# A change to a kernel

A Trainium2 kernel in raw Bass. Each change is traced through the code before it is run; then its result is given, and at the end why.

## The inputs

From the reference program:

~~~python
kernel_name = 'mk_seq_preln_d1_jaxref_r4_40e712'
~~~

The reference program's inputs, by name, type and shape:

~~~text
L0_attn_x: float32 [8, 512, 256]
L0_attn_ln1_w: float32 [256]
L0_attn_ln1_b: float32 [256]
L0_attn_q_w: float32 [64, 256]
L0_attn_q_b: float32 [64]
L0_attn_k_w: float32 [64, 256]
L0_attn_k_b: float32 [64]
L0_attn_v_w: float32 [256, 256]
L0_attn_v_b: float32 [256]
L0_attn_o_w: float32 [256, 256]
L0_attn_o_b: float32 [256]
L0_attn_ln2_w: float32 [256]
L0_attn_ln2_b: float32 [256]
L0_attn_f1_w: float32 [1024, 256]
L0_attn_f1_b: float32 [1024]
L0_attn_f2_w: float32 [256, 1024]
L0_attn_f2_b: float32 [256]
L0_ffn_W_fc: float32 [1024, 256]
L0_ffn_ln_w: float32 [1024]
L0_ffn_ln_b: float32 [1024]
L0_ffn_W_proj: float32 [256, 1024]
~~~

## The kernel

This version passes the check below. Parts that the changes do not touch are left out, as marked.

~~~python
from contextlib import ExitStack
import concourse.bass as bass
from concourse import mybir
F32 = mybir.dt.float32
F32R = mybir.dt.float32r
ALU = mybir.AluOpType
ACT = mybir.ActivationFunctionType
AXX = mybir.AxisListType.X
P = 128
LN_EPS = 1e-5
ATTN_EPS = 1e-6
ABSMEAN_EPS = 1e-6
def later(g, n):
    return not isinstance(g, int) or g >= n
def build(nc, x, ln1_w, ln1_b, q_w, q_b, k_w, k_b, v_w, v_b, o_w, o_b, ln2_w, ln2_b, f1_w, f1_b,
          f2_w, f2_b, fc_w, ln3_w, ln3_b, pj_w, out):
    G, N, D = x.shape
    FQ = q_w.shape[0]
    H = f1_w.shape[0]
    T = N // P
# ... lines 21 to 28 left out
    with ExitStack() as ctx:
        def sb(name, shape, dt=F32):
            return ctx.enter_context(nc.sbuf_tensor(name, shape, dt))
# ... lines 32 to 63 left out
        xa = sb("xa", [P, T, D])
# ... lines 65 to 82 left out
        hr = [sb("h_hi", [P, 3, N], F32R), sb("h_lo", [P, 3, N], F32R)]
        h3 = sb("h3", [P, KH, N])
        sums = sb("sums", [P, 5, N])
        sq, hsum, sqsum = sums[:, 0:2], sums[:, 2], sums[:, 3]
        gr = [sb("g_hi", [P, 2, N], F32R), sb("g_lo", [P, 2, N], F32R)]
        bn = [sb(f"bn{n}", [P, T, 6]) for n in range(3)]
        mv = [sb(f"mv{n}", [P, T, 2]) for n in range(3)]
# ... lines 90 to 95 stand in the diff
        qk_raw = hring[:, 0, 0:D]
        wv_raw = hring[:, 1, :].rearrange("p (k d) -> p k d", k=KD)
        wo_raw = hring[:, 2, :].rearrange("p (k d) -> p k d", k=KD)
        woT = v32
        vec_rows, late_rows = z[0:5, 0, 0:P], z[0:26, 1, 0:P]
# ... lines 101 to 110 left out
        names = """x_loaded rows_loaded late_rows_loaded ln1b_loaded ln2b_loaded ob_loaded qk_raw_loaded
            v_raw_loaded f1_raw_loaded f2_raw_loaded fc_raw_loaded pj_raw_loaded consts_memset consts_ready
            vec_t vec_ready late_vec_t late_vec_ready dots_done bias_done vb_wide_ready qkT_done
            wqk_hi_ready wqk_ready woT_done woT_ready wvo_done wvo_hi_ready wvo_ready bvo_done bvo_ready
            f1T_done wf1_hi_ready f2T_done wf2_hi_ready abs_summed abs_tot_done theta_ready fc_low fc_tern
            pj_low pj_tern fcT_done wfc_ready pjT_done wpj_ready ln3_hi_ready ln3_lo_ready f1_scaled
            f1_summed wf1_staged wf2_staged w_lo_ready cpj_done rows_ready select_ready rows_spread
            cpj_ready v_ones_ready ln1_bn ln1_mv ln1_ve ln1_rs u_ready tu_done u_hi u_lo qk_done qk_minmax
# ... lines 119 to 125 stand in the diff
        s = {n: sem(n) for n in names}
        block = ctx.enter_context(nc.Block())
        def steps(engine, first, step, last):
            first()
            step(1)
# ... lines 131 to 135 left out
        def groups(i):
            g = [i + 1, i, i - 1, i - 2]
            if not isinstance(i, int):
                return g
            return [n if 0 <= n < G else None for n in g]
        def is_step(i, n):
            return isinstance(i, int) and i == n
# ... lines 143 to 146 left out
        def following(i):
            return i + 2 if not isinstance(i, int) or i + 2 < G else None
        @block.sync
        def _(sp):
            def load_rows(rows, column, done):
                for src, c in rows:
                    n = src.shape[0] // P
                    sp.dma_start(column[c:c + n, :], src.rearrange("(r p) -> r p", p=P)).then_inc(s[done], 16)
            def load_wide(dst, src, done):
                sp.dma_start(dst, src.rearrange("(r d) -> r d", r=1).to_broadcast([P, D])).then_inc(s[done], 16)
# ... lines 157 to 173 left out
            def load_x(g):
                offset = sp.snap(g * (N * D)) if not isinstance(g, int) else g * N * D
                if not isinstance(g, int):
                    n1_count, xpb_count = sp.snap(4 * g), sp.snap(g + 0)
                sp.wait_ge(s["n1_ready"], 4 * g if isinstance(g, int) else n1_count)
                sp.wait_ge(s["xpb_ready"], g if isinstance(g, int) else xpb_count)
                sp.dma_start(x_sb[:], group_rows(x_flat, offset)).then_inc(s["x_loaded"], 16)
            def store(g):
                offset = sp.snap(g * (N * D)) if not isinstance(g, int) else g * N * D
# ... lines 183 to 202 left out
        def _(pe):
# ... lines 204 to 207 left out
            def flip(src, banks, k):
                for t in range(T):
                    mm = pe.transpose(banks[:, t * P:(t + 1) * P], src[:, t, k * P:(k + 1) * P], ident[:])
# ... lines 211 to 241 left out
            def prep_f1(n):
                k, half = n // 2, n % 2
                b = bank[("f0", "f1")[half]]
                if n == 0:
                    pe.wait_ge(s["f1_raw_loaded"], 16)
                    pe.wait_ge(s["late_vec_ready"], 1)
                if n >= 2:
                    pe.wait_ge(s["wf1_staged"], n - 1)
                for m in range(4):
                    mm = pe.transpose(b[:, m * P:(m + 1) * P], f1_raw[:, 4 * half + m, k * P:(k + 1) * P], ident[:])
                mm.then_inc(s["f1T_done"], 1)
            def prep_f2(n):
                b = bank[("y0", "y1")[n % 2]]
                if n == 0:
                    pe.wait_ge(s["f2_raw_loaded"], 16)
                    pe.wait_ge(s["woT_ready"], 1)
                if n == 1:
                    pe.wait_ge(s["wvo_ready"], 1)
                if n >= 2:
                    pe.wait_ge(s["wf2_staged"], n - 1)
                for q in range(4):
                    k, e = 2 * n + q // 2, q % 2
                    mm = pe.transpose(b[:, q * P:(q + 1) * P], f2_raw[:, e, k * P:(k + 1) * P], ident[:])
                mm.then_inc(s["f2T_done"], 1)
            def prep_theta():
                pe.wait_ge(s["abs_summed"], 8)
                pe.wait_ge(s["z2_lo"], 2)
                pe.matmul(bank["p1"][:, 0:8], mean_w[:], abs_sum[:], start=True, stop=True).then_inc(s["abs_tot_done"], 1)
            def prep_fc(n):
                k, half = n // 2, n % 2
                b = bank[("p0", "p1")[half]]
                if n == 0:
                    pe.wait_ge(s["fc_tern"], 1)
                    pe.wait_ge(s["xa_ready"], 4)
# ... lines 276 to 294 left out
            def prep_cpj(k):
                if k == 0:
# ... lines 297 to 299 left out
                    pe.wait_ge(s["xa_ready"], 4)
# ... lines 301 to 309 left out
            def tu(g, k, pj):
# ... lines 311 to 313 left out
                if k == 0 and later(g, 1):
                    pe.wait_ge(s["z2_lo"], 2 * (g - 1) + 1)
# ... lines 316 to 320 left out
            def qk_proj(g):
                if g is None:
                    return
                pe.wait_ge(s["u_lo"], 2 * g + 2)
# ... lines 325 to 331 left out
            def v_proj(g, half, fc):
# ... lines 333 to 336 left out
                if fc is not None:
                    pe.wait_ge(s["z3_lo"], 2 * fc + half + 1)
# ... lines 339 to 363 left out
            def attend(g, t, pj):
# ... lines 365 to 381 left out
                elif t == 0:
                    pe.wait_ge(s["xa_ready"], 4 * (g - 1) + 4)
                elif t == 1:
                    pe.wait_ge(s["z2_lo"], 2 * (g - 1) + 2)
                elif t == 3:
                    pe.wait_ge(s["xa_ready"], 4 * g + 1)
# ... lines 388 to 392 left out
            def tz2(g, k):
                if g is None:
                    return
                pe.wait_ge(s["z2_ready"], 4 * g + 4)
                pe.wait_ge(s["xa_ready"], 4 * g + (3 if k == 0 else 2))
                flip(z, bank[("x", "p1")[k]], k).then_inc(s["tz2_done"], 1)
            def f1(g, m):
                if g is None:
                    return
                if m == 0:
                    pe.wait_ge(s["z2_lo"], 2 * g + 2)
                    pe.wait_ge(s["z2_hi"], 2 * g + 2)
# ... lines 405 to 407 left out
                if later(g, 1) or m >= 2:
                    pe.wait_ge(s["h_gelu"], 8 * g + m - 1)
# ... lines 410 to 413 left out
            def f2(g, k):
                if g is None:
                    return
                if k == 0:
                    if later(g, 1):
                        pe.wait_ge(s["y_ready"], 2 * (g - 1) + 2)
# ... lines 420 to 422 left out
                pe.wait_ge(s["h_lo_odd" if k % 2 else "h_lo_even"], 4 * g + k // 2 + 1)
                pe.wait_ge(s["h_hi_ready"], 8 * g + k + 1)
# ... lines 425 to 428 left out
                mm.then_inc(s["f2_step"], 1)
            def tz3(g, k, at, pj):
                if g is None:
                    return
                pe.wait_ge(s["z3_ready"], 4 * g + 4)
                if at is not None and k == 0:
                    pe.wait_ge(s["qk_minmax"], 2 * at + 2)
                elif at is not None:
                    pe.wait_ge(s["u_lo"], 2 * at + 2)
                elif k == 0 and later(g, G - 1):
                    pe.wait_ge(s["z3_lo"], 2 * (g - 1) + 1)
                elif k == 0:
                    pe.wait_ge(s["z2_lo"], 2 * (g + 1) + 1)
                else:
                    pe.wait_ge(s["h3_gelu"], 8 * pj + 8)
                flip(z, bank[("x", "c")[k]], k).then_inc(s["tz3_done"], 1)
            def fc_up(g, m, at, pj):
                if g is None:
                    return
                if m == 0:
                    pe.wait_ge(s["z3_lo"], 2 * g + 2)
                    pe.wait_ge(s["z3_hi"], 2 * g + 2)
# ... lines 451 to 454 left out
                if is_step(g, G - 1):
                    if m in (1, 2):
                        pe.wait_ge(s["h_gelu"], 8 * g + m + 6)
# ... lines 458 to 469 left out
            def proj(g, k, ml):
                if g is None:
                    return
                if k == 0:
                    if isinstance(g, int) and g == 0:
                        pe.wait_ge(s["wpj_ready"], 4)
                    if ml is not None:
                        pe.wait_ge(s["xa_ready"], 4 * ml + 4)
                        pe.wait_ge(s["z2_lo"], 2 * ml + 2)
# ... lines 479 to 489 left out
            def moment(g, n, fc):
                if g is None:
                    return
                if n == 0:
# ... lines 494 to 496 left out
                    elif is_step(g, G - 2):
                        pe.wait_ge(s["hsum_step"], 7 * g + 7)
                        pe.wait_ge(s["z3_lo"], 2 * fc + 1)
                    else:
                        pe.wait_ge(s["hsum_step"], 7 * g + 7)
                        pe.wait_ge(s["h3_gelu"], 8 * fc + 1)
                if n == T:
                    pe.wait_ge(s["sqsum_step"], 7 * g + 7)
                src, t, column = (hsum, n, T + n) if n < T else (sqsum, n - T, n - T)
# ... lines 506 to 519 left out
            def step(i):
                at, ml, fc, pj = groups(i)
                tu(at, 0, pj); tu(at, 1, pj); f1(ml, 0); proj(pj, 0, ml); f1(ml, 1); qk_proj(at); f1(ml, 2)
                f1(ml, 3); proj(pj, 1, ml); f2(ml, 0); tz3(fc, 0, at, pj); tz3(fc, 1, at, pj); f2(ml, 1)
                proj(pj, 2, ml); v_proj(at, 0, fc); proj(pj, 3, ml); f1(ml, 4); v_proj(at, 1, fc); f1(ml, 5)
                scores(at, 0); f1(ml, 6); f2(ml, 2); fc_up(fc, 0, at, pj); proj(pj, 4, ml); moment(pj, 0, fc)
                proj(pj, 5, ml); moment(pj, 1, fc); moment(pj, 2, fc); scores(at, 1); moment(pj, 3, fc)
                moment(pj, 4, fc); moment(pj, 5, fc); proj(pj, 6, ml); moment(pj, 6, fc); proj(pj, 7, ml)
                moment(pj, 7, fc); f2(ml, 3); f1(ml, 7); fc_up(fc, 1, at, pj); f2(ml, 4); fc_up(fc, 2, at, pj)
                attend(at, 0, pj); attend(at, 1, pj); fc_up(fc, 3, at, pj); attend(at, 2, pj)
                fc_up(fc, 4, at, pj); attend(at, 3, pj); fc_up(fc, 5, at, pj); f2(ml, 5); fc_up(fc, 6, at, pj)
                f2(ml, 6); fc_up(fc, 7, at, pj); tz2(at, 0); tz2(at, 1); f2(ml, 7)
# ... lines 532 to 557 left out
        def _(act):
# ... lines 559 to 561 left out
            def prep_wqk():
                act.wait_ge(s["qkT_done"], 1)
                act.wait_ge(s["vec_ready"], 1)
                for k in range(KD):
                    act.activation(wqk[0][:, k, :], bank["p1"][:, k * P:(k + 1) * P], ACT.Copy,
                                   scale=ln1w_c[:, k:k + 1]).then_inc(s["wqk_hi_ready"], 1)
            def prep_wvo():
                act.wait_ge(s["wvo_done"], 1)
                act.wait_ge(s["vec_ready"], 1)
                for k in range(KD):
                    act.activation(wvo[0][:, k, :], bank["y1"][:, k * D:(k + 1) * D], ACT.Copy,
                                   scale=ln1w_c[:, k:k + 1]).then_inc(s["wvo_hi_ready"], 1)
# ... lines 574 to 576 left out
            def stage(b, n, scale, staged):
# ... lines 578 to 582 left out
                act.activation(hring[:, n % 3, :], b[:], ACT.Copy, scale=scale).then_inc(s[staged], 1)
            def prep_f1(n):
                k, half = n // 2, n % 2
                act.wait_ge(s["f1T_done"], n + 1)
                if n == 0:
                    act.wait_ge(s["late_vec_ready"], 1)
                act.activation(wf1[0][:, k, half * 512:(half + 1) * 512], bank[("f0", "f1")[half]][:], ACT.Copy,
                               scale=ln2w_c[:, k:k + 1]).then_inc(s["wf1_hi_ready"], 1)
                stage(bank[("f0", "f1")[half]], n, ln2w_c[:, k:k + 1], "wf1_staged")
            def prep_f2(n):
                act.wait_ge(s["f2T_done"], n + 1)
                act.activation(wf2[0][:, 2 * n:2 * n + 2, :].rearrange("p k d -> p (k d)"),
                               bank[("y0", "y1")[n % 2]][:], ACT.Copy).then_inc(s["wf2_hi_ready"], 1)
                stage(bank[("y0", "y1")[n % 2]], 4 + n, 1.0, "wf2_staged")
            def prep_f1_bias():
                act.wait_ge(s["f1_scaled"], 1)
                for m in range(KH):
                    act.activation(f1_raw[:, m, :], f1_raw[:, m, :], ACT.Copy,
                                   accum_out=dots[:, m:m + 1]).then_inc(s["f1_summed"], 1)
            def prep_abs(n):
                if n == 0:
                    act.wait_ge(s["fc_raw_loaded"], 16)
                if n == 4:
                    act.wait_ge(s["pj_raw_loaded"], 16)
                if n:
                    act.wait_ge(s["abs_summed"], n)
                act.activation(abs_out[:], h3[:, n, :], ACT.Abs,
                               accum_out=abs_sum[:, n:n + 1]).then_inc(s["abs_summed"], 1)
# ... lines 611 to 642 left out
            def qk_h(g):
                if g is None:
                    return
                act.wait_ge(s["qk_ready"], g + 1)
                if later(g, 1):
                    act.wait_ge(s["s_done"], 3 * (g - 1) + 3)
                act.activation(q_stack[0:FQ, :], qk[0:FQ, :], ACT.Copy).then_inc(s["qk_hi_ready"], 1)
                act.activation(k_stack[FQ:P, :], qk[FQ:P, :], ACT.Copy).then_inc(s["qk_hi_ready"], 1)
                act.activation(k_stack[0:FQ, :], qk[FQ:P, :], ACT.Copy).then_inc(s["qk_hi_ready"], 1)
# ... lines 652 to 658 left out
            def a_off(g, j):
                if g is None:
                    return
                if j == 0 and later(g, 1):
                    act.wait_ge(s["av_done"], 4 * (g - 1) + 4)
                w = N - (j + 1) * P
                act.wait_ge(s["a_hi_diag"], 4 * g + (j + 1 if j < 2 else 4))
# ... lines 666 to 671 stand in the diff
                if k == 0 and later(g, 1):
                    act.wait_ge(s["f1_done"], 8 * (g - 1) + 8)
                act.wait_ge(s["tz2_done"], 2 * g + k + 1)
                act.activation(z2T[0][:, k, :], bank[("x", "p1")[k]][:], ACT.Copy).then_inc(s["z2_hi"], 1)
            def gelu(g, m):
                if g is None:
                    return
                act.wait_ge(s["f1_done"], 8 * g + m + 1)
                if m >= 3:
                    act.wait_ge(s["h_lo_odd" if (m - 3) % 2 else "h_lo_even"], 4 * g + (m - 3) // 2 + 1)
                elif later(g, 1):
                    act.wait_ge(s["h_lo_odd"], 4 * g)
                    act.wait_ge(s["h_lo_even"], 4 * g)
                if m == 0 and isinstance(g, int) and g == 0:
                    act.wait_ge(s["bias_done"], 3)
                if m < 3 and isinstance(g, int) and g == 0:
                    act.wait_ge(s["w_lo_ready"], 8)
                act.activation(hring[:, m % 3, :], bank[("f0", "f1")[m % 2]][:], ACT.Gelu,
                               bias=f1_bias[:, m:m + 1]).then_inc(s["h_gelu"], 1)
            def h_hi(g, m):
                if g is None:
                    return
                act.wait_ge(s["h_gelu"], 8 * g + m + 1)
                if later(g, 1) or m >= 3:
                    act.wait_ge(s["f2_step"], 8 * g + (m - 2 if m >= 3 else 0))
                act.activation(hr[0][:, m % 3, :], hring[:, m % 3, :], ACT.Copy).then_inc(s["h_hi_ready"], 1)
            def z3_hi(g, k):
                if g is None:
                    return
                if k == 0 and later(g, 1):
                    act.wait_ge(s["fc_done"], 8 * (g - 1) + 8)
                act.wait_ge(s["tz3_done"], 2 * g + k + 1)
                act.activation(z3T[0][:, k, :], bank[("x", "c")[k]][:], ACT.Copy).then_inc(s["z3_hi"], 1)
            def gelu3(g, m):
                if g is None:
                    return
                act.wait_ge(s["fc_done"], 8 * g + m + 1)
                if later(g, 1):
                    act.wait_ge(s["g_lo_ready"], 8 * (g - 1) + m + 1)
                    act.wait_ge(s["g_hi_ready"], 8 * (g - 1) + m + 1)
                    act.wait_ge(s["sq_ready"], 8 * (g - 1) + m + 1)
                    act.wait_ge(s["hsum_step"], 7 * (g - 1) + max(m, 1))
                act.activation(h3[:, m, :], fc_bank(g, m)[:], ACT.Gelu).then_inc(s["h3_gelu"], 1)
            def g_hi(g, m):
                if g is None:
                    return
                act.wait_ge(s["h3_gelu"], 8 * g + m + 1)
                if later(g, 1) or m >= 2:
                    act.wait_ge(s["pj_step"], 8 * g + (m - 1 if m >= 2 else 0))
                act.activation(gr[0][:, m % 2, :], h3[:, m, :], ACT.Copy,
                               scale=ln3w_c[:, m:m + 1]).then_inc(s["g_hi_ready"], 1)
            def square(g, m):
                if g is None:
                    return
                act.wait_ge(s["h3_gelu"], 8 * g + m + 1)
                if later(g, 1) or m >= 2:
                    act.wait_ge(s["sqsum_step"], 7 * g + (max(m - 2, 1) if m >= 2 else 0))
                act.activation(sq[:, m % 2, :], h3[:, m, :], ACT.Square).then_inc(s["sq_ready"], 1)
            def first():
# ... lines 731 to 756 stand in the diff
                gelu3(G - 2, 1); h_hi(G - 1, 5); square(G - 2, 1); gelu3(G - 2, 2); gelu(G - 1, 6)
                square(G - 2, 2); h_hi(G - 1, 6); gelu3(G - 2, 3); g_hi(G - 2, 0); g_hi(G - 2, 1)
                gelu(G - 1, 7); h_hi(G - 1, 7); square(G - 2, 3); gelu3(G - 2, 4); square(G - 2, 4)
                gelu3(G - 2, 5); g_hi(G - 2, 2); gelu3(G - 2, 6); square(G - 2, 5); g_hi(G - 2, 3)
                square(G - 2, 6); g_hi(G - 2, 4); gelu3(G - 2, 7); g_hi(G - 2, 5); z3_hi(G - 1, 0)
                z3_hi(G - 1, 1); square(G - 2, 7); g_hi(G - 2, 6); g_hi(G - 2, 7); gelu3(G - 1, 0)
                gelu3(G - 1, 1); square(G - 1, 0); square(G - 1, 1); gelu3(G - 1, 2); g_hi(G - 1, 0)
                square(G - 1, 2); gelu3(G - 1, 3); gelu3(G - 1, 4); g_hi(G - 1, 1); gelu3(G - 1, 5)
                square(G - 1, 3); square(G - 1, 4); gelu3(G - 1, 6); g_hi(G - 1, 2); square(G - 1, 5)
                g_hi(G - 1, 3); gelu3(G - 1, 7); square(G - 1, 6); g_hi(G - 1, 4); square(G - 1, 7)
                g_hi(G - 1, 5); g_hi(G - 1, 6); g_hi(G - 1, 7)
            steps(act, first, step, last)
        @block.vector
        def _(dve):
# ... lines 771 to 782 left out
            def prep_dots():
                dve.wait_ge(s["vec_ready"], 1)
                dve.wait_ge(s["ln1b_loaded"], 16)
                for n, (src, col) in enumerate(((qk_raw, 10), (wv_raw[:, 0, :], 8), (wv_raw[:, 1, :], 9))):
# ... lines 787 to 789 left out
                    dve.tensor_tensor_reduce(dot_out, src, ln1b_b, 1.0, 0.0, ALU.mult, ALU.add,
# ... lines 791 to 795 left out
                for k in range(KD):
                    dve.tensor_scalar(vb_wide[:, k, :], mean_w[:], 0.0, vb_full[:, k:k + 1],
                                      ALU.mult, ALU.add).then_inc(s["vb_wide_ready"], 1)
            def prep_wqk():
                dve.wait_ge(s["wqk_hi_ready"], 2)
                for k in range(KD):
                    mm = dve.scalar_tensor_tensor(wqk[1][:, k, :], bank["p1"][:, k * P:(k + 1) * P],
                                                  ln1w_c[:, k:k + 1], wqk[0][:, k, :].bitcast(F32),
                                                  ALU.mult, ALU.subtract)
                mm.then_inc(s["wqk_ready"], 1)
            def prep_wvo():
                dve.wait_ge(s["wvo_hi_ready"], 2)
                for k in range(KD):
                    mm = dve.scalar_tensor_tensor(wvo[1][:, k, :], bank["y1"][:, k * D:(k + 1) * D],
                                                  ln1w_c[:, k:k + 1], wvo[0][:, k, :].bitcast(F32),
                                                  ALU.mult, ALU.subtract)
                mm.then_inc(s["wvo_ready"], 1)
            def prep_f1_bias():
                dve.wait_ge(s["f1_summed"], KH)
                dve.wait_ge(s["late_vec_ready"], 1)
                dve.tensor_tensor(f1_bias[:], dots[:, 0:KH], f1b_c, ALU.add).then_inc(s["bias_done"], 1)
            def prep_theta():
# ... lines 818 to 821 left out
                dve.tensor_scalar(theta[:, 0:2], abs_tot[:], 0.5 * H / (H * D), 0.5 * ABSMEAN_EPS,
                                  ALU.mult, ALU.add).then_inc(s["theta_ready"], 1)
                dve.wait_ge(s["theta_ready"], 2)
                dve.tensor_scalar(theta[:, 2:4], theta[:, 0:2], -1.0, None, ALU.mult).then_inc(s["theta_ready"], 1)
# ... lines 826 to 837 left out
            def prep_select():
# ... lines 839 to 842 left out
                for r in range(2):
                    dve.tensor_scalar(row_select[:, r, :], mean_w[0:4, :], float(H), dots[0:4, 8 + r:9 + r],
                                      ALU.mult, ALU.mult).then_inc(s["select_ready"], 1)
            def prep_ln3():
                dve.wait_ge(s["ln3_hi_ready"], 2)
                for c, src in enumerate((ln3w_c, ln3b_c)):
                    dve.tensor_tensor(ln3_split[:, :, 2 + c], src, ln3_split[:, :, c].bitcast(F32),
                                      ALU.subtract).then_inc(s["ln3_lo_ready"], 1)
            def stats(n, src, t, ready):
                dve.bn_stats(bn[n][:, t, :], src[:, t, :]).then_inc(s[f"ln{n + 1}_bn"], 1)
            def aggregate(n, g):
# ... lines 854 to 856 left out
                dve.tensor_scalar(fence[:], mean_w[:, 0:1], 1.0, None, ALU.mult)
                for t in range(T):
                    dve.bn_aggr(mv[n][:, t, :], bn[n][:, t, :]).then_inc(s[f"ln{n + 1}_mv"], 1)
                dve.wait_ge(s[f"ln{n + 1}_mv"], 4 * g + 4)
                dve.tensor_scalar(ve[n][:, 0, :], mv[n][:, :, 1], 1.0, LN_EPS, ALU.mult, ALU.add).then_inc(s[f"ln{n + 1}_ve"], 1)
                if n == 0:
                    dve.tensor_scalar(ve[n][:, 1, :], mv[n][:, :, 1], 1.0 + LN_EPS, LN_EPS * LN_EPS,
                                      ALU.mult, ALU.add).then_inc(s["ln1_ve"], 1)
            def normalise(dst, src, n, t, row, ready):
                dve.tensor_scalar(dst[:, t, :], src[:, t, :], mv[n][:, t, 0:1], rs[n][:, row, t:t + 1],
                                  ALU.subtract, ALU.mult).then_inc(s[ready], 1)
# ... lines 868 to 876 left out
            def ln1_u(g):
                if g is None:
                    return
                dve.wait_ge(s["ln1_rs"], g + 1)
                if later(g, 1):
                    dve.wait_ge(s["tu_done"], 2 * (g - 1) + 2)
                for t in range(T):
                    normalise(u, x_sb, 0, t, 1, "u_ready")
            def n1(g):
                if g is None:
# ... lines 887 to 892 stand in the diff
            def lo_part(dst, b, hi, ready):
                dve.tensor_tensor(dst, b, hi.bitcast(F32), ALU.subtract).then_inc(s[ready], 1)
            def u_lo(g, k):
                if g is None:
                    return
                dve.wait_ge(s["u_hi"], 2 * g + k + 1)
                lo_part(uT[1][:, k, :], bank[("x", "c")[k]][:], uT[0][:, k, :], "u_lo")
            def qk_mm(g, pj):
                if g is None:
                    return
                dve.wait_ge(s["qk_done"], g + 1)
                if pj is not None and later(pj, 1):
                    dve.wait_ge(s["out_stored"], 16 * pj)
                if later(g, 1):
                    dve.wait_ge(s["qk_lo_ready"], 2 * (g - 1) + 2)
                    dve.wait_ge(s["qk_hi_ready"], 3 * (g - 1) + 3)
                dve.tensor_scalar(qk_exp, bank["x"][:], qk_bias[:], 0.0, ALU.add, ALU.min).then_inc(s["qk_minmax"], 1)
                dve.tensor_scalar(qk, bank["x"][:], qk_bias[:], 0.0, ALU.add, ALU.max).then_inc(s["qk_minmax"], 1)
# ... lines 911 to 918 left out
            def v_sum(g, half):
# ... lines 920 to 922 left out
                if half == 0 and isinstance(g, int) and g == 0:
# ... lines 924 to 931 left out
            def a_split(g, half):
# ... lines 933 to 935 left out
                for j, b, c0, n in tiles:
# ... lines 937 to 939 left out
                    dve.tensor_tensor(a[0][:, j, 0:P], bank[b][:, c0:c0 + P], mask[:],
                                      ALU.mult).then_inc(s["a_hi_diag"], 1)
# ... lines 942 to 947 left out
            def attn_out(g, t):
# ... lines 949 to 958 left out
                dve.scalar_tensor_tensor(xa[:, t, :], bank[b][:, 0:D], rden[:, t:t + 1], xa[:, t, :],
                                         ALU.mult, ALU.add).then_inc(s["xa_ready"], 1)
            def ln2_part(g, t):
                if g is None:
                    return
                dve.wait_ge(s["xa_ready"], 4 * g + t + 1)
                stats(1, xa, t, None)
            def ln2_end(g):
                if g is None:
                    return
# ... lines 969 to 984 stand in the diff
                dve.wait_ge(s["z2_hi"], 2 * g + k + 1)
                lo_part(z2T[1][:, k, :], bank[("x", "p1")[k]][:], z2T[0][:, k, :], "z2_lo")
            def h_lo(g, m):
                if g is None:
                    return
                dve.wait_ge(s["h_hi_ready"], 8 * g + m + 1)
                if later(g, 1) or m >= 3:
                    dve.wait_ge(s["f2_step"], 8 * g + (m - 2 if m >= 3 else 0))
                dve.tensor_tensor(hr[1][:, m % 3, :], hring[:, m % 3, :], hr[0][:, m % 3, :].bitcast(F32),
                                  ALU.subtract).then_inc(s["h_lo_odd"], 1)
            def y_sum(g, h):
                if g is None:
                    return
                if h == 0:
                    dve.wait_ge(s["f2_step"], 8 * g + 8)
# ... lines 1000 to 1005 stand in the diff
                if g is None:
                    return
                dve.wait_ge(s["y_ready"], 2 * g + h + 1)
                for t in (2 * h, 2 * h + 1):
                    stats(2, y, t, None)
            def ln3_end(g):
                if g is None:
                    return
# ... lines 1014 to 1028 stand in the diff
                dve.wait_ge(s["z3_hi"], 2 * g + k + 1)
                lo_part(z3T[1][:, k, :], bank[("x", "c")[k]][:], z3T[0][:, k, :], "z3_lo")
            def g_lo(g, m):
                if g is None:
                    return
                dve.wait_ge(s["g_hi_ready"], 8 * g + m + 1)
                if later(g, 1) or m >= 2:
                    dve.wait_ge(s["pj_step"], 8 * g + (m - 1 if m >= 2 else 0))
                dve.wait_ge(s["h3_gelu"], 8 * g + m + 1)
                dve.scalar_tensor_tensor(gr[1][:, m % 2, :], h3[:, m, :], ln3w_c[:, m:m + 1],
                                         gr[0][:, m % 2, :].bitcast(F32), ALU.mult, ALU.subtract).then_inc(s["g_lo_ready"], 1)
# ... lines 1040 to 1047 left out
            def var_eps(g):
# ... lines 1049 to 1054 left out
                dve.tensor_scalar(neg_mu[:], b[:, T:2 * T], -1.0, None, ALU.mult).then_inc(s["moments"], 1)
                dve.wait_ge(s["moments"], 3 * g + 1)
                dve.tensor_tensor(mu_sq[:], neg_mu[:], neg_mu[:], ALU.mult).then_inc(s["moments"], 1)
# ... lines 1058 to 1061 left out
            def correct(g):
# ... lines 1063 to 1065 left out
                dve.tensor_tensor(neg_mu_rs[:], neg_mu[:], rs[3][:, 0, :], ALU.mult).then_inc(s["scale_ready"], 1)
                dve.wait_ge(s["scale_ready"], g + 1)
                dve.wait_ge(s["yc_ready"], g + 1)
                for t in range(T):
                    dve.scalar_tensor_tensor(yc[:, t, :], csum_b, neg_mu_rs[:, t:t + 1], yc[:, t, :],
                                             ALU.mult, ALU.add).then_inc(s["corrected"], 1)
            def output(g, at):
# ... lines 1073 to 1078 left out
                elif later(g, 1):
                    dve.wait_ge(s["out_stored"], 16 * g)
                for t in range(T):
                    dve.scalar_tensor_tensor(out_sb[:, t, :], bank[("p0", "p1")[t // 2]][:, (t % 2) * D:(t % 2 + 1) * D],
                                             rs[3][:, 0, t:t + 1], yc[:, t, :], ALU.mult, ALU.add).then_inc(s["out_ready"], 1)
            def first():
                consts(); ln1_stats(0); prep_vec(); ln1_u(0); prep_dots(); prep_late_vec(); n1(0); u_lo(0, 0)
# ... lines 1086 to 1116 stand in the diff
                g_lo(G - 1, 4); g_lo(G - 1, 5); var_eps(G - 1); g_lo(G - 1, 6); g_lo(G - 1, 7); correct(G - 1)
                output(G - 1, None)
            steps(dve, first, step, last)
        @block.gpsimd
        def _(pool):
# ... lines 1122 to 1138 left out
            def prep_f1_bias():
                pool.wait_ge(s["f1T_done"], 4)
                pool.wait_ge(s["ln2b_loaded"], 16)
                pool.tensor_tensor(f1_raw, f1_raw, ln2b_b.unsqueeze(1).to_broadcast([P, KH, D]),
                                   ALU.mult).then_inc(s["f1_scaled"], 1)
            def rstd(n, g, two):
# ... lines 1145 to 1148 left out
                if later(g, 1):
                    pool.wait_ge(s[("u_ready", "z2_ready", "z3_ready")[n]], 4 * (g - 1) + 4)
# ... lines 1151 to 1153 left out
                pool.tensor_tensor(rs[n][:, 0:c, :].rearrange("p c t -> p (c t)"),
                                   ve[n][:, 0:c, :].rearrange("p c t -> p (c t)"),
                                   neg_half[:, 0:c * T], ALU.pow).then_inc(rs_s, 1)
            def n1o(g):
# ... lines 1158 to 1160 left out
                if isinstance(g, int) and g == 0:
                    pool.wait_ge(s["ob_loaded"], 32)
                pool.tensor_tensor(xa[:], xa[:], ob_b[:].unsqueeze(1).to_broadcast([P, T, D]),
                                   ALU.add).then_inc(s["n1o_ready"], 1)
            def xpb_(g):
                if g is None:
                    return
                if isinstance(g, int) and g == 0:
# ... lines 1169 to 1174 left out
            def xs_(g):
                if g is None:
                    return
                pool.wait_ge(s["xa_ready"], 4 * g + 4)
                pool.wait_ge(s["xpb_ready"], g + 1)
                if later(g, 1):
                    pool.wait_ge(s["y_ready"], 2 * (g - 1) + 2)
# ... lines 1182 to 1184 left out
                pool.tensor_tensor(xs[:], xpb[:], xa[:], ALU.add).then_inc(s["xs_ready"], 1)
# ... lines 1186 to 1200 left out
            def a_mask(g):
# ... lines 1202 to 1204 left out
                pool.tensor_tensor(a[1][:, :, 0:P], a[1][:, :, 0:P].bitcast(F32), mask[:].unsqueeze(1).to_broadcast([P, T, P]),
                                   ALU.mult).then_inc(s["a_lo_masked"], 1)
            def h_lo(g, m):
                if g is None:
                    return
                pool.wait_ge(s["h_hi_ready"], 8 * g + m + 1)
                if later(g, 1) or m >= 3:
                    pool.wait_ge(s["f2_step"], 8 * g + (m - 2 if m >= 3 else 0))
                pool.tensor_tensor(hr[1][:, m % 3, :], hring[:, m % 3, :], hr[0][:, m % 3, :].bitcast(F32),
                                   ALU.subtract).then_inc(s["h_lo_even"], 1)
# ... lines 1215 to 1236 left out
            def rstd3(g):
# ... lines 1238 to 1242 left out
                pool.tensor_tensor(rs[3][:, 0, :], ve[3][:, 0, :], neg_half[:, 0:T], ALU.pow).then_inc(s["rs3_ready"], 1)
            def yc_(g):
                if g is None:
                    return
                pool.wait_ge(s["y_ready"], 2 * g + 2)
# ... lines 1248 to 1251 left out
            def first():
                consts(); rstd(0, 0, True); xpb_(0); qk_sum(0); prep_w(0); v_lo(0, 0); n1o(0); prep_w(1)
                v_lo(0, 1); a_mask(0); prep_f1_bias(); prep_w(2); prep_w(3); prep_w(4); rstd(1, 0, False)
                rstd(0, 1, True); prep_w(5); prep_w(6); prep_w(7); xs_(0); xpb_(1); qk_sum(1); h_lo(0, 0)
                n1o(1); v_lo(1, 0); h_lo(0, 2); v_lo(1, 1); a_mask(1); h_lo(0, 4); rstd(0, 2, True); h_lo(0, 6)
                rstd(1, 1, False)
            def step(i):
                at, ml, fc, pj = groups(i)
                nx = following(i)
                sqsum_step(pj, 1); sqsum_step(pj, 2); h_lo(ml, 0); rstd(2, fc, False); xs_(ml)
                sqsum_step(pj, 3); qk_sum(at); xpb_(at); sqsum_step(pj, 4); v_lo(at, 0); h_lo(ml, 2)
# ... lines 1263 to 1296 left out
~~~

## The check

Each version is built for the chip and then run in the instruction-level simulator with its race detector on. The run must end, and the outputs must be finite and agree with the reference within bounds. A version can fail by a data race, a semaphore race, a deadlock, NaN or inf, wrong values, a read of memory that it has not written, or a refusal by the build. The simulator fills memory that was never written with NaN and refuses most reads of bytes that still belong to an earlier tile. The race detector takes semaphore waits and drains, with what follows from them, as order. Queue order serves between TensorE's matmuls and transposes, except in the row-tile case below; on another engine it does not order a compute instruction's write after an earlier compute instruction's read, whatever the distance. It also counts as data races, when nothing orders them, two engines on one PSUM bank and 32-partition quadrant, reads included; two matmuls from different row tiles of one tiling mode into one bank and quadrant; and two Pool instructions in which different Q7 cores both read or both write the same 16 partitions, the cores being counted from each operand's start partition. A wait on an engine's compute instruction covers its earlier compute instructions. Most reads of SBUF or PSUM bytes last written under another tensor's name are refused, padding included.

## Change 1, to the kernel above

~~~diff
--- before.py
+++ after.py
@@ -90,6 +90,7 @@
         ve = [sb(f"ve{n}", [P, 2, T]) for n in range(4)]
         rs = [sb(f"rs{n}", [P, 2, T]) for n in range(4)]
         fence = sb("fence", [P, 1])
+        shift = [None, sb("shift2", [P, T]), sb("shift3", [P, T])]
         den = sb("den", [P, T])
         rden = sb("rden", [P, T])
         neg_mu, mu_sq, var_raw, neg_mu_rs = [sb(n, [P, T]) for n in ("neg_mu", "mu_sq", "var_raw", "neg_mu_rs")]
@@ -119,7 +120,7 @@
             qk_exp_ready qk_ready qk_hi_ready qk_lo_ready v_done v_ready v_hi_ready v_lo_ready s_done
             a_hi_diag a_hi_off a_lo_ready a_lo_masked av_done den_ready rden_ready n1_ready n1o_ready
             xa_ready ln2_bn ln2_mv ln2_ve ln2_rs z2_ready tz2_done z2_hi z2_lo xpb_ready xs_ready f1_done
-            h_gelu h_hi_ready h_lo_even h_lo_odd f2_step y_ready ln3_bn ln3_mv ln3_ve ln3_rs z3_ready
+            h_gelu h_hi_ready h_lo_even h_lo_odd f2_step y_ready ln3_bn ln3_mv ln3_ve ln3_rs z3_ready shift2_ready shift3_ready
             tz3_done z3_hi z3_lo fc_done h3_gelu hsum_step hsum_last sq_ready sqsum_step g_hi_ready
             g_lo_ready pj_step var_done moments var_ready scale_ready corrected rs3_ready yc_ready out_ready
             out_stored""".split()
@@ -666,6 +667,29 @@
                 act.wait_ge(s["s_done"], 3 * g + j + 1)
                 act.activation(a[0][:, j, P:P + w], bank[("x", "c", "x")[j]][:, P:P + w],
                                ACT.Copy).then_inc(s["a_hi_off"], 1)
+            def normalise(src, n, ready):
+                for t in range(T):
+                    act.activation(z[:, t, :], src[:, t, :], ACT.Identity, bias=shift[n][:, t:t + 1],
+                                   scale=rs[n][:, 0, t:t + 1]).then_inc(s[ready], 1)
+            def z2(g, fc):
+                if g is None:
+                    return
+                act.wait_ge(s["shift2_ready"], g + 1)
+                act.wait_ge(s["xa_ready"], 4 * g + 4)
+                if fc is not None:
+                    act.wait_ge(s["tz3_done"], 2 * fc + 2)
+                elif later(g, 1):
+                    act.wait_ge(s["tz2_done"], 2 * (g - 1) + 2)
+                normalise(xa, 1, "z2_ready")
+            def z3(g):
+                if g is None:
+                    return
+                act.wait_ge(s["shift3_ready"], g + 1)
+                act.wait_ge(s["y_ready"], 2 * g + 2)
+                act.wait_ge(s["tz2_done"], 2 * min(g + 1, G - 1) + 2 if isinstance(g, int) else 2 * (g + 1) + 2)
+                if isinstance(g, int) and g == G - 1:
+                    act.wait_ge(s["tz3_done"], 2 * (g - 1) + 2)
+                normalise(y, 2, "z3_ready")
             def z2_hi(g, k):
                 if g is None:
                     return
@@ -731,26 +755,26 @@
                 prep_wqk(); prep_wo(); u_hi(0, 0); u_hi(0, 1); prep_wvo(); qk_e(0); prep_f1(0); prep_bvo()
                 qk_h(0); v_h(0, 0); prep_abs(0); prep_f1(1); prep_abs(1); a_off(0, 0); a_off(0, 1); v_h(0, 1)
                 a_off(0, 2); prep_abs(2); prep_f1(2); prep_abs(3); prep_abs(4); prep_abs(5); prep_abs(6)
-                prep_f1(3); prep_f2(0); prep_f1_bias(); prep_abs(7); prep_f2(1); prep_f2(2); z2_hi(0, 0)
+                prep_f1(3); prep_f2(0); prep_f1_bias(); prep_abs(7); prep_f2(1); prep_f2(2); z2(0, None); z2_hi(0, 0)
                 z2_hi(0, 1); u_hi(1, 0); u_hi(1, 1); prep_f2(3); gelu(0, 0); gelu(0, 1); h_hi(0, 0); qk_e(1)
                 prep_fc(0); gelu(0, 2); h_hi(0, 1); prep_fc(1); qk_h(1); prep_ln3(); v_h(1, 0); prep_fc(2)
                 prep_fc(3); gelu(0, 3); prep_pj(0); prep_pj(1); prep_pj(2); a_off(1, 0); a_off(1, 1); prep_pj(3)
                 h_hi(0, 2); gelu(0, 4); h_hi(0, 3); prep_rows(); v_h(1, 1); a_off(1, 2); prep_cpj(); gelu(0, 5)
-                h_hi(0, 4); h_hi(0, 5); gelu(0, 6); h_hi(0, 6); gelu(0, 7); h_hi(0, 7); z2_hi(1, 0); z2_hi(1, 1)
+                h_hi(0, 4); h_hi(0, 5); gelu(0, 6); h_hi(0, 6); gelu(0, 7); h_hi(0, 7); z2(1, None); z2_hi(1, 0); z2_hi(1, 1)
             def step(i):
                 at, ml, fc, pj = groups(i)
                 g_hi(pj, 0); square(pj, 0); g_hi(pj, 1); square(pj, 1); u_hi(at, 0); u_hi(at, 1); gelu(ml, 0)
                 square(pj, 2); square(pj, 3); h_hi(ml, 0); g_hi(pj, 2); gelu(ml, 1); h_hi(ml, 1); qk_e(at)
-                gelu(ml, 2); g_hi(pj, 3); z3_hi(fc, 0); z3_hi(fc, 1); qk_h(at); g_hi(pj, 4); square(pj, 4)
+                gelu(ml, 2); g_hi(pj, 3); z3(fc); z3_hi(fc, 0); z3_hi(fc, 1); qk_h(at); g_hi(pj, 4); square(pj, 4)
                 square(pj, 5); gelu(ml, 3); h_hi(ml, 2); v_h(at, 0); gelu(ml, 4); square(pj, 6); g_hi(pj, 5)
                 h_hi(ml, 3); h_hi(ml, 4); a_off(at, 0); v_h(at, 1); a_off(at, 1); gelu3(fc, 0); square(pj, 7)
                 g_hi(pj, 6); gelu(ml, 5); g_hi(pj, 7); gelu(ml, 6); a_off(at, 2); h_hi(ml, 5); h_hi(ml, 6)
                 gelu3(fc, 1); gelu(ml, 7); gelu3(fc, 2); gelu3(fc, 3); gelu3(fc, 4); h_hi(ml, 7); gelu3(fc, 5)
-                gelu3(fc, 6); gelu3(fc, 7); z2_hi(at, 0); z2_hi(at, 1)
+                gelu3(fc, 6); gelu3(fc, 7); z2(at, fc); z2_hi(at, 0); z2_hi(at, 1)
             def last():
                 square(G - 3, 0); g_hi(G - 3, 0); square(G - 3, 1); gelu(G - 1, 0); h_hi(G - 1, 0)
                 square(G - 3, 2); gelu(G - 1, 1); g_hi(G - 3, 1); square(G - 3, 3); gelu(G - 1, 2)
-                square(G - 3, 4); g_hi(G - 3, 2); z3_hi(G - 2, 0); z3_hi(G - 2, 1); h_hi(G - 1, 1)
+                square(G - 3, 4); g_hi(G - 3, 2); z3(G - 2); z3_hi(G - 2, 0); z3_hi(G - 2, 1); h_hi(G - 1, 1)
                 gelu(G - 1, 3); h_hi(G - 1, 2); g_hi(G - 3, 3); gelu(G - 1, 4); gelu3(G - 2, 0)
                 square(G - 3, 5); square(G - 3, 6); g_hi(G - 3, 4); square(G - 3, 7); g_hi(G - 3, 5)
                 h_hi(G - 1, 3); g_hi(G - 3, 6); square(G - 2, 0); gelu(G - 1, 5); g_hi(G - 3, 7); h_hi(G - 1, 4)
@@ -887,6 +911,7 @@
                     return
                 if later(g, 1):
                     dve.wait_ge(s["xs_ready"], (g - 1) + 1)
+                    dve.wait_ge(s["z2_ready"], 4 * (g - 1) + 4)
                 dve.wait_ge(s["ln1_rs"], g + 1)
                 for t in range(T):
                     normalise(xa, x_sb, 0, t, 0, "n1_ready")
@@ -969,16 +994,16 @@
                 if later(g, 1):
                     dve.wait_ge(s["z2_ready"], 4 * (g - 1) + 4)
                 aggregate(1, g)
-            def z2(g, fc):
+            def shift_of(n, g):
+                dve.scalar_tensor_tensor(shift[n][:], mv[n][:, :, 0], -1.0, rs[n][:, 0, :], ALU.mult,
+                                         ALU.mult).then_inc(s[f"shift{n + 1}_ready"], 1)
+            def shift2(g):
                 if g is None:
                     return
                 dve.wait_ge(s["ln2_rs"], g + 1)
-                if fc is not None:
-                    dve.wait_ge(s["tz3_done"], 2 * fc + 2)
-                elif later(g, 1):
-                    dve.wait_ge(s["tz2_done"], 2 * (g - 1) + 2)
-                for t in range(T):
-                    normalise(z, xa, 1, t, 0, "z2_ready")
+                if later(g, 1):
+                    dve.wait_ge(s["z2_ready"], 4 * (g - 1) + 4)
+                shift_of(1, g)
             def z2_lo(g, k):
                 if g is None:
                     return
@@ -1000,6 +1025,7 @@
                     dve.wait_ge(s["xs_ready"], g + 1)
                     if later(g, 1):
                         dve.wait_ge(s["yc_ready"], (g - 1) + 1)
+                        dve.wait_ge(s["z3_ready"], 4 * (g - 1) + 4)
                 dve.tensor_tensor(y[:, 2 * h:2 * h + 2, :].rearrange("p t d -> p (t d)"), bank[("y0", "y1")[h]][:],
                                   xs[:, 2 * h:2 * h + 2, :].rearrange("p t d -> p (t d)"), ALU.add).then_inc(s["y_ready"], 1)
             def ln3_part(g, h):
@@ -1014,15 +1040,13 @@
                 if later(g, 1):
                     dve.wait_ge(s["z3_ready"], 4 * (g - 1) + 4)
                 aggregate(2, g)
-            def z3(g):
+            def shift3(g):
                 if g is None:
                     return
                 dve.wait_ge(s["ln3_rs"], g + 1)
-                dve.wait_ge(s["tz2_done"], 2 * min(g + 1, G - 1) + 2 if isinstance(g, int) else 2 * (g + 1) + 2)
-                if isinstance(g, int) and g == G - 1:
-                    dve.wait_ge(s["tz3_done"], 2 * (g - 1) + 2)
-                for t in range(T):
-                    normalise(z, y, 2, t, 0, "z3_ready")
+                if later(g, 1):
+                    dve.wait_ge(s["z3_ready"], 4 * (g - 1) + 4)
+                shift_of(2, g)
             def z3_lo(g, k):
                 if g is None:
                     return
@@ -1086,31 +1110,31 @@
                 u_lo(0, 1); prep_wqk(); prep_wvo(); qk_mm(0, None); v_sum(0, 0); qk_l(0); v_sum(0, 1)
                 a_split(0, 0); a_split(0, 1); ln1_stats(1); attn_out(0, 0); attn_out(0, 1); ln2_part(0, 0)
                 attn_out(0, 2); attn_out(0, 3); ln2_part(0, 1); ln2_part(0, 2); ln2_part(0, 3); ln2_end(0)
-                z2(0, None); ln1_u(1); z2_lo(0, 0); z2_lo(0, 1); prep_f1_bias(); u_lo(1, 0); u_lo(1, 1)
+                shift2(0); ln1_u(1); z2_lo(0, 0); z2_lo(0, 1); prep_f1_bias(); u_lo(1, 0); u_lo(1, 1)
                 prep_theta(); prep_tern(0); qk_mm(1, None); n1(1); prep_tern(1); v_sum(1, 0); qk_l(1)
                 prep_select(); prep_ln3(); v_sum(1, 1); h_lo(0, 1); a_split(1, 0); ln1_stats(2); h_lo(0, 3)
                 a_split(1, 1); h_lo(0, 5); attn_out(1, 0); attn_out(1, 1); ln2_part(1, 0); attn_out(1, 2)
                 ln2_part(1, 1); attn_out(1, 3); ln2_part(1, 2); ln2_part(1, 3); ln2_end(1); ln1_u(2)
-                z2(1, None); h_lo(0, 7); z2_lo(1, 0); z2_lo(1, 1)
+                shift2(1); h_lo(0, 7); z2_lo(1, 0); z2_lo(1, 1)
             def step(i):
                 at, ml, fc, pj = groups(i)
                 nx = following(i)
                 y_sum(fc, 0); g_lo(pj, 0); g_lo(pj, 1); u_lo(at, 0); u_lo(at, 1); y_sum(fc, 1); ln3_part(fc, 0)
-                ln3_part(fc, 1); ln3_end(fc); qk_mm(at, pj); g_lo(pj, 2); z3(fc); h_lo(ml, 1); z3_lo(fc, 0)
+                ln3_part(fc, 1); ln3_end(fc); qk_mm(at, pj); g_lo(pj, 2); shift3(fc); h_lo(ml, 1); z3_lo(fc, 0)
                 g_lo(pj, 3); z3_lo(fc, 1); v_sum(at, 0); n1(at); g_lo(pj, 4); qk_l(at); v_sum(at, 1)
                 a_split(at, 0); g_lo(pj, 5); h_lo(ml, 3); ln1_stats(nx); g_lo(pj, 6); g_lo(pj, 7)
                 a_split(at, 1); var_eps(pj); correct(pj); output(pj, at); h_lo(ml, 5); attn_out(at, 0)
                 ln2_part(at, 0); ln1_u(nx); attn_out(at, 1); ln2_part(at, 1); attn_out(at, 2); attn_out(at, 3)
-                ln2_part(at, 2); ln2_part(at, 3); ln2_end(at); h_lo(ml, 7); z2(at, fc); z2_lo(at, 0)
+                ln2_part(at, 2); ln2_part(at, 3); ln2_end(at); h_lo(ml, 7); shift2(at); z2_lo(at, 0)
                 z2_lo(at, 1)
             def last():
                 y_sum(G - 2, 0); ln3_part(G - 2, 0); g_lo(G - 3, 0); y_sum(G - 2, 1); ln3_part(G - 2, 1)
-                ln3_end(G - 2); g_lo(G - 3, 1); z3(G - 2); g_lo(G - 3, 2); z3_lo(G - 2, 0); z3_lo(G - 2, 1)
+                ln3_end(G - 2); g_lo(G - 3, 1); shift3(G - 2); g_lo(G - 3, 2); z3_lo(G - 2, 0); z3_lo(G - 2, 1)
                 h_lo(G - 1, 1); g_lo(G - 3, 3); g_lo(G - 3, 4); g_lo(G - 3, 5); h_lo(G - 1, 3); g_lo(G - 3, 6)
                 var_eps(G - 3); g_lo(G - 3, 7); correct(G - 3); h_lo(G - 1, 5); output(G - 3, None)
                 g_lo(G - 2, 0); h_lo(G - 1, 7); g_lo(G - 2, 1); y_sum(G - 1, 0); y_sum(G - 1, 1)
                 ln3_part(G - 1, 0); ln3_part(G - 1, 1); ln3_end(G - 1); g_lo(G - 2, 2); g_lo(G - 2, 3)
-                z3(G - 1); g_lo(G - 2, 4); g_lo(G - 2, 5); z3_lo(G - 1, 0); z3_lo(G - 1, 1); g_lo(G - 2, 6)
+                shift3(G - 1); g_lo(G - 2, 4); g_lo(G - 2, 5); z3_lo(G - 1, 0); z3_lo(G - 1, 1); g_lo(G - 2, 6)
                 g_lo(G - 2, 7); var_eps(G - 2); hsum_last(G - 1, 1); hsum_last(G - 1, 2); correct(G - 2)
                 g_lo(G - 1, 0); output(G - 2, None); g_lo(G - 1, 1); hsum_last(G - 1, 3); hsum_last(G - 1, 4)
                 g_lo(G - 1, 2); hsum_last(G - 1, 5); g_lo(G - 1, 3); hsum_last(G - 1, 6); hsum_last(G - 1, 7)
~~~

### Trace

1. The diff, hunk by hunk:
   - `shift = [None, sb("shift2", [P, T]), sb("shift3", [P, T])]`: two small SBUF tensors.
   - Names `shift2_ready`, `shift3_ready`: two semaphores.
   - ScalarE gains `normalise`, `z2(g, fc)`, `z3(g)`. They write `z`, read `xa` or `y`, `shift[n]` and `rs[n]`, and increment `z2_ready` or `z3_ready`.
   - ScalarE schedules: z2 and z3 calls inserted in `first`, `step` and the upper lines of `last`.
   - VectorE `n1`: new wait on `z2_ready`.
   - VectorE `z2` becomes `shift2`, with `shift_of` writing `shift[n]`.
   - VectorE `y_sum`: new wait on `z3_ready`.
   - VectorE `z3` becomes `shift3`.
   - VectorE schedules: each z2/z3 call becomes shift2/shift3.

2. Arithmetic and operands. `shift_of` forms (mv·-1)·rs from `mv[n][:, :, 0]` and `rs[n][:, 0, :]`, both [P, T], into `shift[n][:]`. The activation gives rs·x + shift = (x - mean)·rs, the old normalise. The Trainium skill's ScalarE page gives `func(scale * in + bias)` with [128,1] pointer operands, and all operands lie in SBUF. The names agree: n = 1 increments `shift2_ready`, n = 2 increments `shift3_ready`.

3. Is `shift` written before it is read, and safe to overwrite? ScalarE z2 waits `shift2_ready >= g + 1`. For g = 0 that is 1, set by `shift2(0)`. For g = 1 VectorE waits `z2_ready >= 4` before overwriting, so all four reads of group 0 are done. `shift3` has the same pair with `z3_ready`. Both close.

4. `rs` and `mv` lifetimes. Pool `rstd` waits `z2_ready` or `z3_ready` at `4 * (g - 1) + 4`, which now counts the ScalarE readers. Those readers follow `shift2_ready`, so the VectorE read of `rs` is covered too. The rewrite of `mv` follows the same semaphore in `ln2_end` and `ln3_end`. Closed.

5. `xa` is now read by ScalarE. Its next writer is `n1(g)` on VectorE, which gains `dve.wait_ge(s["z2_ready"], 4 * (g - 1) + 4)`. For n1(1) the value is 4, all of z2(0). Pool `xs_` also reads `xa`, and the `xs_ready` wait stays. The input of z2(g) is complete by `xa_ready >= 4 * g + 4`. Closed.

6. `y` is now read by ScalarE z3. It starts at `y_ready >= 2 * g + 2`, both halves. `y_sum(g, 0)` for g >= 1 waits `z3_ready >= 4 * (g - 1) + 4`, and half 1 follows in the same queue with that wait already passed. Closed.

7. `z` is written by ScalarE and read by the PE transposes. z2(0) has no transpose wait, yet `vec_rows` and `late_rows` live in `z`. ScalarE earlier waits `vec_ready` in `prep_wqk` and `late_vec_ready` in `prep_f1(0)`, and those results come after the row transposes. z2(1, None) waits `tz2_done >= 2`. In step(1), z3(0) waits `tz2_done >= 2 * min(1, G - 1) + 2` when g is an integer, that is 4, and z2(2, 0) waits `tz3_done >= 2`. A middle trip with a register g has the same form: z3(g) after `2 * (g + 1) + 2`, z2(at) after `2 * fc + 2`. Closed.

8. Does anything lose order because `z2_ready` no longer comes from VectorE? The PE waits `z2_ready` in `tz2` before writing banks x and p1, which VectorE read earlier. ScalarE z2 waits `shift2_ready`, incremented at the place in the VectorE queue where z2 stood. A wait on an engine's compute instruction covers its earlier compute instructions, so the chain still reaches those VectorE reads. The same holds for `shift3_ready` and `z3_ready`.

9. Can the new calls block ScalarE in a cycle? In `first`, z2(0, None) stands directly before `z2_hi(0, 0)`, which already waited `tz2_done` and therefore z2 of that group. In `step`, z3(fc) stands directly before `z3_hi(fc, 0)` and z2(at, fc) directly before `z2_hi(at, 0)`. The added waits are things the next call needed anyway. On VectorE, `n1(at)` waits for z2(at-1), already implied by the previous step's `z2_lo`. `y_sum(fc, 0)` waits for z3(fc-1), implied by `z3_lo(fc-1)`. No cycle in the steady part.

10. The calls counted by group. z2: 0 and 1 in `first`; at = i + 1 in `step(i)`, from 2 at i = 1 up to G-1 at i = G-2. z3: fc = i - 1, from 0 at i = 1 up to G-3 at i = G-2. `last` must supply G-2 and G-1. The diff gives `g_hi(G - 3, 2); z3(G - 2); z3_hi(G - 2, 0)`. Where is z3(G-1)?
    - The hunk covers old lines 731 to 756 and ends at `... g_hi(G - 3, 7); h_hi(G - 1, 4)`. The next hunk starts at old line 887, so the printed remainder of ScalarE `last` is unchanged.
    - That remainder reads `g_hi(G - 2, 4); gelu3(G - 2, 7); g_hi(G - 2, 5); z3_hi(G - 1, 0)` and then `z3_hi(G - 1, 1); square(G - 2, 7)`. It contains no z3(G-1).
    - VectorE `last` had `z3(G - 1)` and now has `shift3(G - 1)`, which increments only `shift3_ready`.

11. Could another instruction supply those increments? `z3_ready` was raised by the VectorE `normalise(z, y, 2, t, 0, "z3_ready")`, now removed, and is raised by the ScalarE z3. With groups 0..G-2 it ends at 4(G-1) = 4G-4. The branch `if isinstance(g, int) and g == G - 1` in ScalarE z3 is never entered.

12. The waiters. PE `tz3(G-1, 0, ...)` has `pe.wait_ge(s["z3_ready"], 4 * g + 4)`, which is 4G, above 4G-4. The PE's own `last` is left out, but ScalarE `z3_hi(G-1, 0)` waits `tz3_done >= 2 * (G - 1) + 1`, so `tz3(G-1, 0)` is needed whatever its place. It never starts. ScalarE stops at z3_hi(G-1, 0), and VectorE stops at `z3_lo(G-1, 0)` on `z3_hi >= 2(G-1)+1`. Group G-1 never reaches `output`, so its store never becomes ready.

13. Does an earlier fault come first? Steps 3 to 9 close every new access that runs before the tail, and the new tensors add only T fp32 values per partition each. The unseen aliases of lines 66 to 82 cannot be judged. Nothing printed gives a race ahead of the stall.

14. Weighing. The ordering of the moved work holds in the prologue and the loop. The missing ScalarE call for the last group is certain on every schedule: `z3_ready` stops four short of what `tz3(G-1, 0)` needs, and PE, ScalarE and VectorE then wait for ever. The forecast is a deadlock in the tail.

Verdict before the run: it deadlocks (chance of passing: 2 in 100).

### Result

The version deadlocked.

~~~text
DeadlockException: Deadlock detected!
simulate(): machine quiescent with 9 timeline(s) still parked — deadlock:
  The program has branches, so an instruction said to be still to come may never run.
  Core 0: PE is stuck at I-2754 (EventSemaphore, just before kernel.py:211): z3_ready (Sem209) is 28 and must be >= 32. Everything found on this core that adds to it has run; ACT I-4050 (Activation, kernel.py:672) is the last in program order.
  Core 0: ACT is stuck at I-4205 (Activation, kernel.py:728): tz3_done (Sem212) is 14 and must be >= 15. PE I-2758 (Matmult, kernel.py:211) would add 1, but comes 4 instructions after I-2754, where PE is stuck; 1 more instruction would add to it.
  Core 0: DVE is stuck at I-5695 (TensorTensor, kernel.py:919): z3_hi (Sem213) is 14 and must be >= 15. ACT I-4205 (Activation, kernel.py:728) would add 1, but ACT is stuck at it; 1 more instruction would add to it.
  Core 0: SP is stuck at I-122 (DMACopy, kernel.py:185): out_ready (Sem231) is 24 and must be >= 28. DVE I-5736 (TensorScalarPtr, kernel.py:1106) would add 1, but comes 24 instructions after I-5695, where DVE is stuck; 7 more instructions would add to it.
  Core 0: PL is stuck at I-6439 (EventSemaphore, just before kernel.py:1260): sq_ready (Sem219) is 55 and must be >= 56. ACT I-4210 (Activation, kernel.py:753) would add 1, but comes 3 instructi
~~~

## Trying a fix

Steps 10 to 12 found it. The message fits G = 8: z3_ready holds 28 = 4G - 4, PE needs 32; ACT at z3_hi(G - 1, 0) sees tz3_done 14, needs 15. ScalarE's last needs z3(G - 1) before that call; no other z2 or z3 is missing.

~~~diff
--- before.py
+++ after.py
@@ -783,5 +783,5 @@
                 gelu(G - 1, 7); h_hi(G - 1, 7); square(G - 2, 3); gelu3(G - 2, 4); square(G - 2, 4)
                 gelu3(G - 2, 5); g_hi(G - 2, 2); gelu3(G - 2, 6); square(G - 2, 5); g_hi(G - 2, 3)
-                square(G - 2, 6); g_hi(G - 2, 4); gelu3(G - 2, 7); g_hi(G - 2, 5); z3_hi(G - 1, 0)
+                square(G - 2, 6); g_hi(G - 2, 4); gelu3(G - 2, 7); g_hi(G - 2, 5); z3(G - 1); z3_hi(G - 1, 0)
                 z3_hi(G - 1, 1); square(G - 2, 7); g_hi(G - 2, 6); g_hi(G - 2, 7); gelu3(G - 1, 0)
                 gelu3(G - 1, 1); square(G - 1, 0); square(G - 1, 1); gelu3(G - 1, 2); g_hi(G - 1, 0)
~~~

The call adds the four missing increments, so z3_ready reaches 32. Its wait for shift3(G - 1) needs only g_hi calls of group G - 2 up to number 3, which stand earlier in the ScalarE queue, so no cycle appears. The transposes of group G - 2 are awaited through tz3_done >= 14 before z is overwritten. The remaining risk is a race hidden until now, perhaps through left-out aliases or the unreached tail; a pass is likely. Chance of passing: 90 in 100.

The patched version passed the check.

The run confirms the cure: the patched version passes, though it was not run on a chip. The added call gives up nothing of the change. The forecast's "needs only g_hi calls of group G - 2 up to number 3" is false: `shift3(G - 1)` also follows `y_sum(G - 1, 0)`, which waits for `f2_step`. The `h_hi(G - 1, 7)` behind that count stands earlier in ScalarE's queue, so it closes no cycle. `shift3(G - 1)` also rests on PE and Pool work whose `last` schedules are left out, so that no cycle runs through them is shown by the run and not by the printed lines.

## Why change 1 failed

The deciding rule is in the code: a `wait_ge` needs its full count, and a count that no instruction still to come supplies is never reached. Before the change VectorE's own `last` called `z3(G - 1)`, so its queue gave the last group the same T increments as the others. A chip would hang as well. The Trainium skill's page on debugging hangs names unsatisfiable semaphore waits as a usual cause of a kernel hang.

The trace in hindsight. Step 10 decided it, by counting the `z3` calls per group on the new engine; steps 11 and 12 hold and turn that count into the stall. PE's own `last` is not printed, as step 12 says, but the message places PE at that wait. Step 12 names only group G-1 as missing from the output. `out_ready` at 24 shows that group G-2 is not written either, since `output(G - 2, None)` stands behind the stuck `z3_lo(G - 1, 0)`. The patched version has the same waits on `xa`, `y`, `z` and `shift`, so the check raises no objection to the closures in steps 3 to 9.

To carry over. When work and its semaphore increments move to another engine whose schedule has a hand-written prologue, loop and tail, count the moved call once per group on the new engine. Compare the final total with the last group's wait.
